# A change to a kernel

A Trainium2 kernel in Tile for eight cores. Each change is traced through the code before it is run; then its result is given, and at the end why.

## The inputs

From the reference program:

~~~python
kernel_name = 'mk_recurrent_d1_jaxref_r4_f56dfe'
_drawn_inputs = setup_float32
def setup_float32(seed: int=0):
    np.random.seed(seed)
    _w = jnp.asarray
    def _L0_attn_setup():
        import jax, jax.numpy as jnp
        import numpy as np
        HEADS = 16
        key = jax.random.key(0)
        ks = jax.random.split(key, 5)
        B, T, D = (2, 512, 512)
        s = 0.02
        return {'x': jax.random.normal(ks[0], (B, T, D), dtype=jnp.float32), 'Wq': jax.random.normal(ks[1], (D, D), dtype=jnp.float32) * s, 'Wk': jax.random.normal(ks[2], (D, D), dtype=jnp.float32) * s, 'Wv': jax.random.normal(ks[3], (D, D), dtype=jnp.float32) * s, 'Wo': jax.random.normal(ks[4], (D, D), dtype=jnp.float32) * s}
    _L0_attn_in = _L0_attn_setup()
    def _L0_ffn_setup():
        import jax, jax.numpy as jnp
        import numpy as np
        LN_EPS = 1e-05
        Q_EPS = 1e-05
        def ternary_quantize(w):
            scale = jnp.mean(jnp.abs(w))
            return jnp.clip(jnp.round(w / (scale + Q_EPS)), -1.0, 1.0)
        def layernorm(x, gamma, beta):
            mu = jnp.mean(x, axis=-1, keepdims=True)
            var = jnp.mean(jnp.square(x - mu), axis=-1, keepdims=True)
            return (x - mu) * jax.lax.rsqrt(var + LN_EPS) * gamma + beta
        key = jax.random.key(0)
        k_x, k_w = jax.random.split(key)
        B, S, D_IN, D_OUT = (4, 512, 512, 512)
        x = jax.random.normal(k_x, (B, S, D_IN), dtype=jnp.float32)
        std = np.sqrt(2.0 / D_OUT).astype(np.float32)
        weight = jax.random.normal(k_w, (D_OUT, D_IN), dtype=jnp.float32) * std
        bias = jnp.zeros((D_OUT,), dtype=jnp.float32)
        ln_gamma = jnp.ones((D_IN,), dtype=jnp.float32)
        ln_beta = jnp.zeros((D_IN,), dtype=jnp.float32)
        return {'x': x, 'weight': weight, 'bias': bias, 'ln_gamma': ln_gamma, 'ln_beta': ln_beta}
    _L0_ffn_in = _L0_ffn_setup()
    _d = {'L0_attn_x': _L0_attn_in['x'], 'L0_attn_Wq': _L0_attn_in['Wq'], 'L0_attn_Wk': _L0_attn_in['Wk'], 'L0_attn_Wv': _L0_attn_in['Wv'], 'L0_attn_Wo': _L0_attn_in['Wo'], 'L0_ffn_weight': _L0_ffn_in['weight'], 'L0_ffn_bias': _L0_ffn_in['bias'], 'L0_ffn_ln_gamma': _L0_ffn_in['ln_gamma'], 'L0_ffn_ln_beta': _L0_ffn_in['ln_beta']}
    _x0 = _d['L0_attn_x']
    _d['L0_attn_x'] = jax.random.normal(jax.random.fold_in(jax.random.key(0), 1), (2, 2048, 512), dtype=_x0.dtype)
    del _x0
    return _d
def setup_float32(seed=0):
    import zlib
    import numpy as np
    out = dict(_drawn_inputs(seed))
    spreads = {'L0_ffn_bias': (0.0, 0.8), 'L0_ffn_ln_gamma': (1.0, 0.6), 'L0_ffn_ln_beta': (0.0, 0.8)}
    factors = {'L0_attn_Wq': 8.0, 'L0_attn_Wk': 8.0}
    for name, (base, spread) in spreads.items():
        noise = np.random.default_rng([zlib.crc32(name.encode()), seed]).standard_normal(out[name].shape)
        drawn = base * np.exp(spread * noise) if base else spread * noise
        out[name] = jnp.asarray(drawn.astype(out[name].dtype))
    for name, factor in factors.items():
        out[name] = (out[name] * factor).astype(out[name].dtype)
    return out
def setup_inputs():
    return {k: jnp.asarray(v).astype(jnp.bfloat16) for k, v in setup_float32(0).items()}
~~~

## The kernel

This version passes the check below.

~~~python
from concourse import bass, mybir
from concourse.replica_groups import get_cc_xor_peer_info
ACT = mybir.ActivationFunctionType
OP = mybir.AluOpType
BF = mybir.dt.bfloat16
F32 = mybir.dt.float32
ENG = mybir.EngineType
N_CORES = 8
GROUPS = [list(range(N_CORES))]
T = 2048
D = 512
P = 128
NT = T // P
DH = 32
CW = 48
VW = 4 * CW
SCALE = 1.0 / (T ** 0.5)
EPS = 1e-5
CHUNKS = [(0, 256), (256, 512), (768, 512), (1280, 512), (1792, 256)]
OWN_TILES = [[0, 4], [1], [2], [3]]
W = 256
NS = T // W
ACT_EVAC = (0, 1)
BG = 0.85
DIRECT = 5
def input_shard_spec():
    eight = ("core_a", "core_b", "hbm")
    return {
        "L0_attn_x": ("core_a", None, None),
        "L0_attn_Wq": (None, eight),
        "L0_attn_Wk": (None, eight),
        "L0_attn_Wv": (None, eight),
    }
def kernel(tc, ins, outs):
    nc = tc.nc
    x, out = ins["L0_attn_x"], outs[0]
    pid = nc.sync.partition_id()
    grp = nc.sync.snap(pid % 4)
    with (
        tc.sbuf_pool(name="const", bufs=1) as cst,
        tc.sbuf_pool(name="data", bufs=1) as dat,
        tc.sbuf_pool(name="work", bufs=2) as wrk,
        tc.sbuf_pool(name="probs", bufs=12) as prb,
        tc.sbuf_pool(name="hold", bufs=5) as hld,
        tc.psum_pool(name="ps_s", bufs=3) as ps_s,
        tc.psum_pool(name="ps_a", bufs=1) as ps_a,
        tc.psum_pool(name="ps_m", bufs=1) as ps_m,
    ):
        def bank(shape, dt, name):
            return ps_m.tile(shape, dt, name=name, tag="bank")
        def evac(on_act, dst, src):
            if on_act:
                nc.scalar.copy(dst, src)
            else:
                nc.vector.tensor_copy(dst, src)
        def own_of(i):
            k = next(k for k, m in enumerate(OWN_TILES) if i in m)
            r0 = sum(CHUNKS[m][1] // 4 for m in OWN_TILES[k] if m < i)
            return k, r0, CHUNKS[i][1] // 4
        xown = [dat.tile([P, D], BF, name=f"xown{k}") for k in range(4)]
        ends = x[:, :, :].rearrange("o (q r) d -> (o q) r d", r=256)[0:8:7, bass.ds(grp * 64, 64), :]
        nc.sync.dma_start(out=xown[0][:], in_=ends)
        for i in (1, 2, 3):
            t0, w = CHUNKS[i]
            src = x[0:1, t0:t0 + w, :][:, bass.ds(grp * P, P), :].rearrange("o p d -> (o p) d")
            nc.sync.dma_start(out=xown[i][:], in_=src)
        wsb = {}
        for name in ("Wk", "Wq", "Wv"):
            w = cst.tile([P, 4, 64], BF, name=f"w_{name}")
            nc.scalar.dma_start(out=w[:], in_=ins[f"L0_attn_{name}"][:, :].rearrange("(k p) c -> p k c", p=P))
            wsb[name] = w
        fw = cst.tile([P, 4, D], BF, name="fw")
        nc.sync.dma_start(out=fw[:], in_=ins["L0_ffn_weight"][:, :].rearrange("(k p) c -> p k c", p=P))
        wo = cst.tile([P, 4, D], BF, name="wo")
        gb = cst.tile([8, P], BF, name="gb")
        brow = cst.tile([1, D], BF, name="brow")
        def late_loads():
            nc.sync.dma_start(out=gb[0:4, :], in_=ins["L0_ffn_ln_gamma"][:].rearrange("(k p) -> k p", p=P))
            nc.sync.dma_start(out=gb[4:8, :], in_=ins["L0_ffn_ln_beta"][:].rearrange("(k p) -> k p", p=P))
            nc.sync.dma_start(out=brow[:], in_=ins["L0_ffn_bias"][:].rearrange("(o d) -> o d", o=1))
            nc.sync.dma_start(out=wo[:], in_=ins["L0_attn_Wo"][:, :].rearrange("(k p) c -> p k c", p=P))
        half = cst.tile([P, 4], F32, name="half")
        nc.gpsimd.memset(half[:], -0.5)
        idn = cst.tile([P, P], BF, name="idn")
        nc.gpsimd.memset(idn[:], 1.0)
        nc.gpsimd.affine_select(out=idn[:], in_=idn[:], pattern=[[-1, P]], base=0, channel_multiplier=1,
                                compare_op=OP.is_equal, fill=0.0)
        ones = cst.tile([1, P], BF, name="ones")
        nc.vector.memset(ones[:], 1.0)
        warm = cst.tile([1, 1], F32, name="warm")
        nc.scalar.activation(warm[:], half[0:1, 0:1], ACT.Exp)
        V = cst.tile([P, NT, VW], BF, name="V")
        fil = cst.tile([P, D], BF, name="fil")
        nc.vector.memset(fil[:], 0.0)
        ones_f = cst.tile([P, P], F32, name="ones_f")
        hot = cst.tile([P, 80], BF, name="hot")
        ind = cst.tile([64, NT], BF, name="ind")
        def late_constants():
            nc.gpsimd.memset(V[:].rearrange("p j (c e) -> p (j c) e", e=CW)[:, :, DH:CW], 1.0)
            nc.gpsimd.memset(ones_f[:], 1.0)
            nc.gpsimd.memset(hot[:], 0.0)
            nc.gpsimd.memset(hot[:, 15:48:32], 1.0)
            nc.gpsimd.memset(ind[:], 1.0)
            for m in (0, 32):
                d = ind[m:m + 32, :]
                nc.gpsimd.affine_select(out=d, in_=d, pattern=[[-1, NT]], base=-1, channel_multiplier=1,
                                        compare_op=OP.is_ge, fill=0.0)
        def spin(n):
            ps = bank([P, D], F32, "spin")
            for _ in range(n):
                nc.tensor.matmul(ps[:], lhsT=fil[:, 0:P], rhs=fil[:], start=True, stop=True)
        stt = [cst.tile([P, 6], F32, name=f"st{k}") for k in range(4)]
        mv = [cst.tile([P, 2], F32, name=f"mv{k}") for k in range(4)]
        rs = [cst.tile([P, 1], F32, name=f"rs{k}") for k in range(4)]
        xn = [dat.tile([P, D], BF, name=f"xn{k}") for k in range(4)]
        xoT = [dat.tile([P, 4, P], BF, name=f"xoT{k}") for k in range(4)]
        def stats(k):
            nc.vector.bn_stats(stt[k][:], xown[k][:])
            nc.vector.bn_aggr(mv[k][:], stt[k][:])
            nc.vector.tensor_scalar_add(rs[k][:], mv[k][:, 1:2], EPS)
            nc.gpsimd.tensor_tensor(rs[k][:], rs[k][:], half[:, 0:1], op=OP.pow)
        def norm(k):
            nc.vector.tensor_scalar(xn[k][:], xown[k][:], mv[k][:, 0:1], rs[k][:, 0:1], OP.subtract, OP.mult)
        def tr_own(k):
            tp = bank([P, 4, P], BF, "tp")
            for d in range(4):
                nc.tensor.transpose(tp[:, d, :], xn[k][:, d * P:(d + 1) * P], idn[:])
            yield 0.3
            evac(True, xoT[k][:], tp[:])
        def send(dst, src, **pattern):
            cc, sems = link
            sem = sems.pop(0)
            inc = cc.remote_dma_broadcast_einops(dst, src, remote_sem=sem, **pattern)
            cc.wait_inc(sem, inc, acquire=[dst])
        def gather(got, rows):
            cc, sems = link
            sem = sems.pop(0)
            for arm in tc.SwitchCoreId([ENG.Pool], n=128):
                rank = arm.logical % N_CORES
                to = [get_cc_xor_peer_info(arm.logical ^ rank ^ r, r, node_id_4=arm.node_id_4) for r in range(N_CORES)]
                if rank:
                    cc.remote_dma(got[rows, rank, :], got[rows, 0, :], remote_sem=sem, pid=to[rank].peer_pid,
                                  routing_id=to[rank].peer_routing_id, dma_engine_mask=to[rank].peer_dma_mask)
                else:
                    total = sum(bin(to[r].peer_dma_mask).count("1") for r in range(1, N_CORES))
                    cc.wait_inc(sem, total, acquire=[got[rows, :, :]])
        xg = [dat.tile([P, N_CORES, 4, w // 4], BF, name=f"xg{i}") for i, (t0, w) in enumerate(CHUNKS)]
        def share(i):
            k, r0, n = own_of(i)
            send(xg[i][:], xoT[k][:, :, r0:r0 + n], repeat="R p k f -> S p R k f")
        qT, kT = {}, {}
        def proj_kq(i, name):
            t0, w = CHUNKS[i]
            ps = bank([P, 4, w // 4], F32, "proj")
            for k in range(4):
                for b in range(2):
                    nc.tensor.matmul(ps[64 * b:64 * b + 64, :, :], lhsT=wsb[name][:, k, :],
                                     rhs=xg[i][:, 4 * b:4 * b + 4, k, :], start=k == 0, stop=k == 3,
                                     tile_position=(0, 64 * b), skip_group_check=True)
                yield w * 0.00055
            src = ps[:].rearrange("p g f -> p (g f)")
            if name == "Wk":
                kT[i] = dat.tile([P, w], BF, name=f"k{i}")
                evac(i in ACT_EVAC, kT[i][:], src)
            else:
                qT[i] = dat.tile([P, w], BF, name=f"q{i}")
                evac(i == 1, qT[i][:], src)
        def proj_v(i, part=0):
            t0, w = CHUNKS[i]
            n = w // 4
            per = P // n
            ps = bank([P, 2, 2, 64], F32, "vps")
            for a in range(2):
                for b in range(2):
                    for k in range(4):
                        for u in range(per):
                            g = (2 * part + a) * per + u
                            nc.tensor.matmul(ps[u * n:(u + 1) * n, a, b, :], lhsT=xg[i][:, 4 * b + g, k, :],
                                             rhs=wsb["Wv"][:, k, :], start=k == 0, stop=k == 3,
                                             tile_position=(0, u * n), skip_group_check=True)
                    yield 0.16
            j = t0 // P + 2 * part
            dst = V[:, j:j + 2, :].rearrange("p j (c e) -> p (j c) e", e=CW)[:, :, 0:DH]
            nc.vector.tensor_scalar_mul(dst, ps[:].rearrange("p a b (h e) -> p (a b h) e", e=DH), 0.5)
        def key_tile(j):
            for i, (t0, w) in enumerate(CHUNKS):
                if t0 <= j * P < t0 + w:
                    return i, (j * P - t0) // P
        mine = [dat.tile([P, 2, w], BF, name=f"mine{i}") for i, (t0, w) in enumerate(CHUNKS)]
        acc, probs, held, onorm = {}, {}, {}, {}
        def make_bins(c):
            full = [(j, 0, W) for j in range(2 * c)]
            bins = [[(2 * c, 0, W), (2 * c + 1, P, W - P)]]
            return bins + [full[k:k + 2] for k in range(0, len(full), 2)]
        BINS = [make_bins(c) for c in range(NS)]
        def scores(c, q):
            t0 = c * W
            b = BINS[c][q]
            ip, ia = key_tile(t0 // P)
            sc = [ps_s.tile([P, 2, 512], F32, name="sc") for h in range(2)]
            at = 0
            for (j, off, n) in b:
                kp, ka = key_tile(j)
                for g in range(4):
                    r = slice(32 * g, 32 * g + 32)
                    nc.tensor.matmul(sc[g % 2][:, g // 2, at:at + n], lhsT=kT[kp][r, ka * P:(ka + 1) * P],
                                     rhs=qT[ip][r, ia * P + off:ia * P + off + n], start=True, stop=True,
                                     tile_position=(32 * g, 0))
                at += n
            for h in range(2):
                pt = prb.tile([P, 2, 512], BF, name="pt")
                nc.scalar.activation(pt[:, :, 0:at], sc[h][:, :, 0:at], ACT.Exp, scale=SCALE)
                at2 = 0
                for (j, off, n) in b:
                    if j * P >= t0:
                        d = pt[:, :, at2:at2 + P]
                        nc.gpsimd.affine_select(out=d, in_=d, pattern=[[0, 2], [1, P]], base=0,
                                                channel_multiplier=-1, compare_op=OP.is_ge, fill=1.0)
                    at2 += n
                probs[c, q, h] = pt
        def masked(dst, j, start):
            dst = dst.rearrange("p (c e) -> p c e", e=CW)[:, :, 0:DH + 1]
            nc.tensor.matmul(dst, lhsT=ind[:, j:j + 1].broadcast_to([64, P]), rhs=vtot[:], start=start, stop=True,
                             skip_group_check=True)
        def values(c, q):
            b = BINS[c][q]
            last = q == len(BINS[c]) - 1
            if q == 0:
                acc[c] = ps_a.tile([P, 2 * VW], F32, name="acc")
            if last and c >= DIRECT:
                for a in range(2):
                    masked(acc[c][:, a * VW:(a + 1) * VW], 2 * c + a, False)
            start = q == 0
            for h in range(2):
                pt = probs.pop((c, q, h))
                at = 0
                for z, (j, off, n) in enumerate(b):
                    for bt in range(2):
                        g = 2 * bt + h
                        for a in range(off // P, 2):
                            c0 = a * VW + g * CW
                            s0 = at + a * P - off
                            nc.tensor.matmul(acc[c][:, c0:c0 + CW], lhsT=pt[:, bt, s0:s0 + P],
                                             rhs=V[:, j, g * CW:(g + 1) * CW], start=start,
                                             stop=last and h == 1 and z == len(b) - 1, skip_group_check=True)
                            start = False
                    at += n
            if last:
                if c >= DIRECT:
                    normalise(c, acc.pop(c)[:])
                else:
                    held[c] = hld.tile([P, 2 * VW], F32, name="held")
                    nc.vector.tensor_copy(held[c][:], acc.pop(c)[:])
        def add_masked(c):
            ps = bank([P, 2 * VW], F32, "mps")
            for a in range(2):
                masked(ps[:, a * VW:(a + 1) * VW], 2 * c + a, True)
            yield 0.25
            h = held.pop(c)
            hz = h[:].rearrange("p (c e) -> p c e", e=CW)[:, :, 0:DH + 1]
            mz = ps[:].rearrange("p (c e) -> p c e", e=CW)[:, :, 0:DH + 1]
            nc.vector.tensor_tensor(hz, hz, mz, OP.add)
            normalise(c, h[:])
        def normalise(c, src):
            i, a0 = key_tile(2 * c)
            s = src.rearrange("p (c e) -> p c e", e=CW)
            rec = wrk.tile([P, 8], F32, name="rec")
            nc.vector.reciprocal(rec[:].unsqueeze(2), s[:, :, DH:DH + 1])
            if i not in onorm:
                onorm[i] = dat.tile([P, CHUNKS[i][1] // P, 2, 2, 64], BF, name=f"o{i}")
            o = onorm[i][:, a0:a0 + 2, :, :, :].rearrange("p a b u e -> p (a b) u e")
            nc.vector.tensor_tensor(o[:, :, 0, :].rearrange("p c (h e) -> p c h e", e=DH),
                                    s[:, :, 0:DH].rearrange("p (c h) e -> p c h e", h=2),
                                    rec[:].rearrange("p (c h) -> p c h", h=2).unsqueeze(3)
                                    .broadcast_to([P, 4, 2, DH]), OP.mult)
            nc.vector.tensor_copy(o[:, :, 1, :], o[:, :, 0, :])
        recvs = [dat.tile([P, N_CORES, w // 4], BF, name=f"recv{i}") for i, (t0, w) in enumerate(CHUNKS)]
        gots = [dat.tile([P, N_CORES, D], BF, name=f"got{k}") for k in range(4)]
        def swap(i):
            t0, w = CHUNKS[i]
            n = w // 4
            o = onorm.pop(i)
            tp = bank([P, 2, w], BF, "tp")
            for a in range(w // P):
                for b in range(2):
                    nc.tensor.transpose(tp[:, b, a * P:(a + 1) * P], o[:, a, b, :, :].rearrange("p u e -> p (u e)"), idn[:])
                yield 0.16
            nc.vector.tensor_copy(mine[i][:], tp[:])
            send(recvs[i][:], mine[i][:].rearrange("p b (g f) -> p (b g) f", f=n), rearrange="R p S f -> S p R f")
        vtot = cst.tile([64, 4, DH + 1], BF, name="vtot")
        def tile_sums():
            ps = bank([64, 4, DH + 1], F32, "vs")
            for j in range(NT):
                nc.tensor.matmul(ps[:], lhsT=hot[:, 15 - j:79 - j], rhs=V[:, j, :].rearrange("p (c e) -> p c e", e=CW)[:, :, 0:DH + 1],
                                 start=j == 0, stop=j == NT - 1)
                if j % 4 == 3:
                    yield 0.4
            nc.vector.tensor_copy(vtot[:], ps[:])
            nc.vector.tensor_tensor(vtot[32:64, :, :], ps[32:64, :, :], vtot[32:64, :, :], OP.subtract)
        wqT = cst.tile([P, 4, D], BF, name="wqT")
        wgT = cst.tile([P, 4, D], BF, name="wgT")
        gbT = cst.tile([P, 8], F32, name="gbT")
        betaB = cst.tile([P, 4, P], BF, name="betaB")
        bias2 = cst.tile([P, D], F32, name="bias2")
        wqn = cst.tile([P, 4, D], BF, name="wqn")
        tot = cst.tile([P, 1], F32, name="tot")
        cc2 = cst.tile([P, 4], F32, name="cc2")
        fwf = fw[:].rearrange("p k c -> p (k c)")
        def weight_sum():
            nc.scalar.activation(wqn[:].rearrange("p k c -> p (k c)"), fwf, ACT.Abs, accum_out=tot[:])
        def quantize():
            ps = bank([P, 1], F32, "totp")
            nc.tensor.matmul(ps[:], lhsT=ones_f[:], rhs=tot[:], start=True, stop=True)
            thr = cst.tile([P, 2], F32, name="thr")
            c = 0.5 / (D * D)
            nc.vector.tensor_scalar(thr[:, 0:1], ps[:], c, 0.5 * EPS, OP.mult, OP.add)
            nc.vector.tensor_scalar(thr[:, 1:2], ps[:], -c, -0.5 * EPS, OP.mult, OP.add)
            lo = cst.tile([P, 4 * D], BF, name="lo")
            nc.vector.tensor_scalar(lo[:], fwf, thr[:, 1:2], None, OP.is_lt)
            wqf = wqn[:].rearrange("p k c -> p (k c)")
            nc.vector.tensor_scalar(wqf, fwf, thr[:, 0:1], None, OP.is_gt)
            nc.vector.tensor_tensor(wqf, wqf, lo[:], OP.subtract)
        def gate_terms():
            tg = bank([P, 8], BF, "tg")
            nc.tensor.transpose(tg[:], gb[:], idn[0:8, 0:8])
            yield 0.1
            nc.vector.tensor_copy(gbT[:], tg[:])
            nc.vector.tensor_copy(betaB[:], gbT[:, 4:8].unsqueeze(2).broadcast_to([P, 4, P]))
            den = cst.tile([P, 4], F32, name="den2")
            for k in range(4):
                nc.vector.tensor_scalar(den[:, k:k + 1], mv[k][:, 1:2], 1.0 + EPS, EPS * EPS, OP.mult, OP.add)
            nc.vector.reciprocal(den[:], den[:])
            for k in range(4):
                nc.vector.scalar_tensor_tensor(cc2[:, k:k + 1], mv[k][:, 1:2], EPS, den[:, k:k + 1],
                                               op0=OP.add, op1=OP.mult)
            root = cst.tile([P, 4], F32, name="root")
            nc.gpsimd.memset(root[:], 0.5)
            nc.gpsimd.tensor_tensor(cc2[:], cc2[:], root[:], op=OP.pow)
        def quant_tr(k0):
            tp = bank([P, 2, D], BF, "tp")
            for k in range(2):
                for a in range(4):
                    nc.tensor.transpose(tp[:, k, a * P:(a + 1) * P], wqn[:, a, (k0 + k) * P:(k0 + k + 1) * P], idn[:])
                yield 0.3
            nc.vector.tensor_copy(wqT[:, k0:k0 + 2, :], tp[:])
        def gate_bias():
            ps = bank([P, D], F32, "bps")
            nc.tensor.matmul(ps[:], lhsT=ones[:], rhs=brow[:], start=True, stop=False)
            for k in range(4):
                nc.tensor.matmul(ps[:], lhsT=betaB[:, k, :], rhs=wqT[:, k, :], start=False, stop=k == 3)
                yield 0.27
            nc.vector.tensor_copy(bias2[:], ps[:])
            for k in range(4):
                nc.vector.tensor_scalar(wgT[:, k, :], wqT[:, k, :], gbT[:, k:k + 1], None, OP.mult)
        gate = [cst.tile([P, D], F32, name=f"gate{k}") for k in range(4)]
        def make_gate(a):
            ps = bank([P, D], F32, "hps")
            for k in range(4):
                nc.tensor.matmul(ps[:], lhsT=xoT[a][:, k, :], rhs=wgT[:, k, :], start=k == 0, stop=k == 3)
                yield 0.27
            h = wrk.tile([P, D], F32, name="h")
            nc.vector.scalar_tensor_tensor(h[:], ps[:], cc2[:, a:a + 1], bias2[:], op0=OP.mult, op1=OP.add)
            th = wrk.tile([P, D], F32, name="th")
            nc.scalar.activation(th[:], h[:], ACT.Tanh, scale=0.5)
            nc.vector.scalar_tensor_tensor(gate[a][:], th[:], 1.0, h[:], op0=OP.add, op1=OP.mult)
        def deliver(i):
            t0, w = CHUNKS[i]
            own, r0, n = own_of(i)
            rows = slice(r0, r0 + n)
            recv, got = recvs[i], gots[own]
            pairs = recv[64:P, :, :].rearrange("p (k u) f -> p k u f", u=2)
            nc.vector.tensor_copy(pairs[:, :, 0, :], pairs[:, :, 1, :])
            ps = bank([P, D], F32, "ops")
            for k in range(4):
                nc.tensor.matmul(ps[rows, :], lhsT=recv[:, 2 * k, :], rhs=wo[:, k, :], start=k == 0, stop=k == 3,
                                 tile_position=(0, r0), skip_group_check=True)
                yield 0.27
            sg = wrk.tile([P, D], F32, name="sg")
            nc.vector.tensor_tensor(sg[rows, :], ps[rows, :], gate[own][rows, :], OP.mult)
            nc.vector.tensor_tensor(got[rows, 0, :], sg[rows, :], xown[own][rows, :], OP.add)
            gather(got, rows)
            for b in range(2):
                dst = out[b, t0:t0 + w, :].rearrange("(g i) d -> i g d", g=4)
                nc.sync.dma_start(out=dst, in_=got[rows, 4 * b:4 * b + 4, :])
        order = [(c, q) for c in range(NS) for q in range(len(BINS[c]))]
        tasks, done, state = [], set(), {"now": 0, "budget": 0.0, "cur": None}
        def task(name, at, f, *a):
            tasks.append((name, at, f, a))
        def call(f):
            f()
            return iter(())
        def step():
            if state["cur"] is None:
                for t in tasks:
                    if t[1] <= state["now"]:
                        tasks.remove(t)
                        state["cur"] = (t[0], t[2](*t[3]))
                        break
                else:
                    return False
            name, gen = state["cur"]
            try:
                state["budget"] -= next(gen)
            except StopIteration:
                done.add(name)
                state["cur"] = None
                return False
            return True
        def background():
            state["budget"] = min(state["budget"] + BG, BG)
            while state["budget"] > 0 and step():
                pass
        def finished(*names):
            for n in names:
                while n not in done:
                    if state["cur"] is None:
                        t = next(t for t in tasks if t[0] == n)
                        tasks.remove(t)
                        state["cur"] = (t[0], t[2](*t[3]))
                    step()
                if state["cur"] and state["cur"][0] == n:
                    state["cur"] = None
        def run(*gens):
            for g in gens:
                for _ in g:
                    pass
        task("v1", 1, proj_v, 1, 0)
        task("v1b", 1, proj_v, 1, 1)
        task("k2", 2, proj_kq, 2, "Wk")
        task("q2", 2, proj_kq, 2, "Wq")
        task("v2", 3, proj_v, 2, 0)
        task("v2b", 3, proj_v, 2, 1)
        task("qa", 4, quant_tr, 0)
        task("qb", 4, quant_tr, 2)
        task("gt", 5, gate_terms)
        task("k3", 7, proj_kq, 3, "Wk")
        task("q3", 7, proj_kq, 3, "Wq")
        task("v3", 8, proj_v, 3, 0)
        task("v3b", 8, proj_v, 3, 1)
        task("v4", 9, proj_v, 4)
        task("sums", 10, tile_sums)
        task("gb", 10, gate_bias)
        task("m0", 12, add_masked, 0)
        task("m1", 12, add_masked, 1)
        task("m2", 12, add_masked, 2)
        task("s0", 12, swap, 0)
        task("g0", 12, make_gate, 0)
        task("s1", 14, swap, 1)
        task("k4", 15, proj_kq, 4, "Wk")
        task("g1", 15, make_gate, 1)
        task("m3", 16, add_masked, 3)
        task("d0", 17, deliver, 0)
        task("m4", 18, add_masked, 4)
        task("d1", 18, deliver, 1)
        task("s2", 19, swap, 2)
        task("q4", 19, proj_kq, 4, "Wq")
        task("g2", 20, make_gate, 2)
        task("d2", 22, deliver, 2)
        task("g3", 23, make_gate, 3)
        task("s3", 30, swap, 3)
        task("d3", 32, deliver, 3)
        blank = [gots[k][:, r, :] for k in range(4) for r in range(1, N_CORES)]
        queue = []
        def attend():
            c, q = queue.pop(0)
            i, a = key_tile(2 * c)
            if q == 0:
                finished(*(n for n in (f"v{i}" if a < 2 else f"v{i}b",) if n not in done and i))
            if c >= DIRECT and q == len(BINS[c]) - 1:
                finished("sums")
            values(c, q)
        link = [None, None]
        shared = [t[:] for t in (*xg, *recvs, *gots)]
        with (
            tc.manual_schedule(engines={ENG.PE, ENG.DVE, ENG.Activation, ENG.Pool}),
            tc.collective(replica_groups=GROUPS, shared_outs=shared, sems=15) as cc,
        ):
            link[:] = cc, list(cc.sems)
            late_constants()
            spin(14)
            stats(0)
            stats(1)
            norm(0)
            run(tr_own(0))
            share(0)
            norm(1)
            run(tr_own(1))
            share(1)
            spin(7)
            weight_sum()
            stats(2)
            stats(3)
            norm(2)
            norm(3)
            run(proj_kq(0, "Wk"), proj_kq(0, "Wq"), tr_own(2))
            share(2)
            late_loads()
            for z, (c, q) in enumerate(order):
                state["now"] = z
                i, a = key_tile(2 * c)
                if q == 0 and a == 0 and i > 1:
                    finished(f"k{i}", f"q{i}")
                scores(c, q)
                queue.append((c, q))
                if z == 0:
                    run(proj_kq(1, "Wk"), proj_kq(1, "Wq"), tr_own(3))
                    share(3)
                    share(4)
                    run(proj_v(0))
                    quantize()
                if len(queue) > 2:
                    attend()
                for _ in range(3):
                    if blank and z > 1:
                        nc.vector.memset(blank.pop(), 0.0)
                background()
            state["now"] += 1
            while queue:
                attend()
                background()
            finished(*(t[0] for t in list(tasks)))
            run(swap(4), deliver(4))
~~~

## The check

Each version is built for the chip and then run in the instruction-level simulator with its race detector on. The run must end, and the outputs must be finite and agree with the reference within bounds. A version can fail by a data race, a semaphore race, a deadlock, NaN or inf, wrong values, a read of memory that it has not written, or a refusal by the build. The simulator fills memory that was never written with NaN and refuses most reads of bytes that still belong to an earlier tile. Tile gives a tile its slot at its first write; tiles of one tag take their slots in the order in which the code first writes them, while other ready work may be reordered; a deadlock over slots is found when the kernel is built.

## Change 1, to the kernel above

~~~diff
--- before.py
+++ after.py
@@ -20,8 +20,6 @@
 OWN_TILES = [[0, 4], [1], [2], [3]]
 W = 256
 NS = T // W
-ACT_EVAC = (0, 1)
-BG = 0.85
 DIRECT = 5
 def input_shard_spec():
     eight = ("core_a", "core_b", "hbm")
@@ -149,43 +147,39 @@
             k, r0, n = own_of(i)
             send(xg[i][:], xoT[k][:, :, r0:r0 + n], repeat="R p k f -> S p R k f")
         qT, kT = {}, {}
-        def proj_kq(i, name):
-            t0, w = CHUNKS[i]
-            ps = bank([P, 4, w // 4], F32, "proj")
+        def place(c):
+            i = next(i for i, (t0, w) in enumerate(CHUNKS) if t0 <= c * W < t0 + w)
+            n = CHUNKS[i][1] // 4
+            return i, (c * W - CHUNKS[i][0]) // n, W // n
+        def proj_kq(c, name, ps=None, on_act=False):
+            i, g0, ng = place(c)
+            if ps is None:
+                ps = bank([P, W], F32, "proj")[:]
+            pz = ps.rearrange("p (g f) -> p g f", g=ng)
             for k in range(4):
                 for b in range(2):
-                    nc.tensor.matmul(ps[64 * b:64 * b + 64, :, :], lhsT=wsb[name][:, k, :],
-                                     rhs=xg[i][:, 4 * b:4 * b + 4, k, :], start=k == 0, stop=k == 3,
+                    nc.tensor.matmul(pz[64 * b:64 * b + 64, :, :], lhsT=wsb[name][:, k, :],
+                                     rhs=xg[i][:, 4 * b + g0:4 * b + g0 + ng, k, :], start=k == 0, stop=k == 3,
                                      tile_position=(0, 64 * b), skip_group_check=True)
-                yield w * 0.00055
-            src = ps[:].rearrange("p g f -> p (g f)")
-            if name == "Wk":
-                kT[i] = dat.tile([P, w], BF, name=f"k{i}")
-                evac(i in ACT_EVAC, kT[i][:], src)
-            else:
-                qT[i] = dat.tile([P, w], BF, name=f"q{i}")
-                evac(i == 1, qT[i][:], src)
-        def proj_v(i, part=0):
-            t0, w = CHUNKS[i]
-            n = w // 4
-            per = P // n
-            ps = bank([P, 2, 2, 64], F32, "vps")
-            for a in range(2):
-                for b in range(2):
-                    for k in range(4):
-                        for u in range(per):
-                            g = (2 * part + a) * per + u
-                            nc.tensor.matmul(ps[u * n:(u + 1) * n, a, b, :], lhsT=xg[i][:, 4 * b + g, k, :],
-                                             rhs=wsb["Wv"][:, k, :], start=k == 0, stop=k == 3,
-                                             tile_position=(0, u * n), skip_group_check=True)
-                    yield 0.16
-            j = t0 // P + 2 * part
-            dst = V[:, j:j + 2, :].rearrange("p j (c e) -> p (j c) e", e=CW)[:, :, 0:DH]
-            nc.vector.tensor_scalar_mul(dst, ps[:].rearrange("p a b (h e) -> p (a b h) e", e=DH), 0.5)
-        def key_tile(j):
-            for i, (t0, w) in enumerate(CHUNKS):
-                if t0 <= j * P < t0 + w:
-                    return i, (j * P - t0) // P
+                yield W * 0.00055
+            to = kT if name == "Wk" else qT
+            to[c] = dat.tile([P, W], BF, name=f"{name}{c}")
+            evac(on_act, to[c][:], ps)
+        def proj_v(j):
+            i, g0, ng = place(j // 2)
+            per = ng // 2
+            n = P // per
+            ps = bank([P, 2, 64], F32, "vps")
+            for b in range(2):
+                for k in range(4):
+                    for u in range(per):
+                        g = g0 + (j % 2) * per + u
+                        nc.tensor.matmul(ps[u * n:(u + 1) * n, b, :], lhsT=xg[i][:, 4 * b + g, k, :],
+                                         rhs=wsb["Wv"][:, k, :], start=k == 0, stop=k == 3,
+                                         tile_position=(0, u * n), skip_group_check=True)
+                yield 0.16
+            dst = V[:, j, :].rearrange("p (c e) -> p c e", e=CW)[:, :, 0:DH]
+            nc.vector.tensor_scalar_mul(dst, ps[:].rearrange("p b (h e) -> p (b h) e", e=DH), 0.5)
         mine = [dat.tile([P, 2, w], BF, name=f"mine{i}") for i, (t0, w) in enumerate(CHUNKS)]
         acc, probs, held, onorm = {}, {}, {}, {}
         def make_bins(c):
@@ -196,15 +190,13 @@
         def scores(c, q):
             t0 = c * W
             b = BINS[c][q]
-            ip, ia = key_tile(t0 // P)
             sc = [ps_s.tile([P, 2, 512], F32, name="sc") for h in range(2)]
             at = 0
             for (j, off, n) in b:
-                kp, ka = key_tile(j)
                 for g in range(4):
                     r = slice(32 * g, 32 * g + 32)
-                    nc.tensor.matmul(sc[g % 2][:, g // 2, at:at + n], lhsT=kT[kp][r, ka * P:(ka + 1) * P],
-                                     rhs=qT[ip][r, ia * P + off:ia * P + off + n], start=True, stop=True,
+                    nc.tensor.matmul(sc[g % 2][:, g // 2, at:at + n], lhsT=kT[j // 2][r, j % 2 * P:(j % 2 + 1) * P],
+                                     rhs=qT[c][r, off:off + n], start=True, stop=True,
                                      tile_position=(32 * g, 0))
                 at += n
             for h in range(2):
@@ -262,13 +254,11 @@
             nc.vector.tensor_tensor(hz, hz, mz, OP.add)
             normalise(c, h[:])
         def normalise(c, src):
-            i, a0 = key_tile(2 * c)
             s = src.rearrange("p (c e) -> p c e", e=CW)
             rec = wrk.tile([P, 8], F32, name="rec")
             nc.vector.reciprocal(rec[:].unsqueeze(2), s[:, :, DH:DH + 1])
-            if i not in onorm:
-                onorm[i] = dat.tile([P, CHUNKS[i][1] // P, 2, 2, 64], BF, name=f"o{i}")
-            o = onorm[i][:, a0:a0 + 2, :, :, :].rearrange("p a b u e -> p (a b) u e")
+            onorm[c] = dat.tile([P, 2, 2, 2, 64], BF, name=f"o{c}")
+            o = onorm[c][:].rearrange("p a b u e -> p (a b) u e")
             nc.vector.tensor_tensor(o[:, :, 0, :].rearrange("p c (h e) -> p c h e", e=DH),
                                     s[:, :, 0:DH].rearrange("p (c h) e -> p c h e", h=2),
                                     rec[:].rearrange("p (c h) -> p c h", h=2).unsqueeze(3)
@@ -276,17 +266,19 @@
             nc.vector.tensor_copy(o[:, :, 1, :], o[:, :, 0, :])
         recvs = [dat.tile([P, N_CORES, w // 4], BF, name=f"recv{i}") for i, (t0, w) in enumerate(CHUNKS)]
         gots = [dat.tile([P, N_CORES, D], BF, name=f"got{k}") for k in range(4)]
-        def swap(i):
-            t0, w = CHUNKS[i]
-            n = w // 4
-            o = onorm.pop(i)
-            tp = bank([P, 2, w], BF, "tp")
-            for a in range(w // P):
+        def swap(c):
+            i, g0, ng = place(c)
+            w = CHUNKS[i][1]
+            o = onorm.pop(c)
+            tp = bank([P, 2, W], BF, "tp")
+            for a in range(2):
                 for b in range(2):
                     nc.tensor.transpose(tp[:, b, a * P:(a + 1) * P], o[:, a, b, :, :].rearrange("p u e -> p (u e)"), idn[:])
                 yield 0.16
-            nc.vector.tensor_copy(mine[i][:], tp[:])
-            send(recvs[i][:], mine[i][:].rearrange("p b (g f) -> p (b g) f", f=n), rearrange="R p S f -> S p R f")
+            at = c * W - CHUNKS[i][0]
+            nc.vector.tensor_copy(mine[i][:, :, at:at + W], tp[:])
+            if at + W == w:
+                send(recvs[i][:], mine[i][:].rearrange("p b (g f) -> p (b g) f", f=w // 4), rearrange="R p S f -> S p R f")
         vtot = cst.tile([64, 4, DH + 1], BF, name="vtot")
         def tile_sums():
             ps = bank([64, 4, DH + 1], F32, "vs")
@@ -315,11 +307,12 @@
             c = 0.5 / (D * D)
             nc.vector.tensor_scalar(thr[:, 0:1], ps[:], c, 0.5 * EPS, OP.mult, OP.add)
             nc.vector.tensor_scalar(thr[:, 1:2], ps[:], -c, -0.5 * EPS, OP.mult, OP.add)
-            lo = cst.tile([P, 4 * D], BF, name="lo")
-            nc.vector.tensor_scalar(lo[:], fwf, thr[:, 1:2], None, OP.is_lt)
-            wqf = wqn[:].rearrange("p k c -> p (k c)")
-            nc.vector.tensor_scalar(wqf, fwf, thr[:, 0:1], None, OP.is_gt)
-            nc.vector.tensor_tensor(wqf, wqf, lo[:], OP.subtract)
+            yield 0.2
+            for k in range(4):
+                lo = wrk.tile([P, D], BF, name="lo")
+                nc.vector.tensor_scalar(lo[:], fw[:, k, :], thr[:, 1:2], None, OP.is_lt)
+                nc.vector.scalar_tensor_tensor(wqn[:, k, :], fw[:, k, :], thr[:, 0:1], lo[:], op0=OP.is_gt, op1=OP.subtract)
+                yield None
         def gate_terms():
             tg = bank([P, 8], BF, "tg")
             nc.tensor.transpose(tg[:], gb[:], idn[0:8, 0:8])
@@ -336,136 +329,142 @@
             root = cst.tile([P, 4], F32, name="root")
             nc.gpsimd.memset(root[:], 0.5)
             nc.gpsimd.tensor_tensor(cc2[:], cc2[:], root[:], op=OP.pow)
-        def quant_tr(k0):
-            tp = bank([P, 2, D], BF, "tp")
-            for k in range(2):
-                for a in range(4):
-                    nc.tensor.transpose(tp[:, k, a * P:(a + 1) * P], wqn[:, a, (k0 + k) * P:(k0 + k + 1) * P], idn[:])
-                yield 0.3
-            nc.vector.tensor_copy(wqT[:, k0:k0 + 2, :], tp[:])
-        def gate_bias():
-            ps = bank([P, D], F32, "bps")
-            nc.tensor.matmul(ps[:], lhsT=ones[:], rhs=brow[:], start=True, stop=False)
-            for k in range(4):
-                nc.tensor.matmul(ps[:], lhsT=betaB[:, k, :], rhs=wqT[:, k, :], start=False, stop=k == 3)
-                yield 0.27
-            nc.vector.tensor_copy(bias2[:], ps[:])
-            for k in range(4):
-                nc.vector.tensor_scalar(wgT[:, k, :], wqT[:, k, :], gbT[:, k:k + 1], None, OP.mult)
+        def quant_tr(k):
+            tp = bank([P, D], BF, "tp")
+            for a in range(4):
+                nc.tensor.transpose(tp[:, a * P:(a + 1) * P], wqn[:, a, k * P:(k + 1) * P], idn[:])
+            yield 0.3
+            nc.vector.tensor_copy(wqT[:, k, :], tp[:])
+            nc.vector.tensor_scalar(wgT[:, k, :], wqT[:, k, :], gbT[:, k:k + 1], None, OP.mult)
+        def gate_bias(z):
+            cols = slice(z * 256, (z + 1) * 256)
+            ps = bank([P, 256], F32, "bps")
+            nc.tensor.matmul(ps[:], lhsT=ones[:], rhs=brow[:, cols], start=True, stop=False)
+            for k in range(4):
+                nc.tensor.matmul(ps[:], lhsT=betaB[:, k, :], rhs=wqT[:, k, cols], start=False, stop=k == 3)
+            yield 0.5
+            nc.vector.tensor_copy(bias2[:, cols], ps[:])
         gate = [cst.tile([P, D], F32, name=f"gate{k}") for k in range(4)]
-        def make_gate(a):
-            ps = bank([P, D], F32, "hps")
-            for k in range(4):
-                nc.tensor.matmul(ps[:], lhsT=xoT[a][:, k, :], rhs=wgT[:, k, :], start=k == 0, stop=k == 3)
-                yield 0.27
-            h = wrk.tile([P, D], F32, name="h")
-            nc.vector.scalar_tensor_tensor(h[:], ps[:], cc2[:, a:a + 1], bias2[:], op0=OP.mult, op1=OP.add)
-            th = wrk.tile([P, D], F32, name="th")
-            nc.scalar.activation(th[:], h[:], ACT.Tanh, scale=0.5)
-            nc.vector.scalar_tensor_tensor(gate[a][:], th[:], 1.0, h[:], op0=OP.add, op1=OP.mult)
-        def deliver(i):
+        hs = {}
+        def make_gate(a, z):
+            cols = slice(z * 256, (z + 1) * 256)
+            ps = bank([P, 256], F32, "hps")
+            for k in range(4):
+                nc.tensor.matmul(ps[:], lhsT=xoT[a][:, k, :], rhs=wgT[:, k, cols], start=k == 0, stop=k == 3)
+            yield 0.5
+            if z == 0:
+                hs[a] = wrk.tile([P, D], F32, name="h")
+            nc.vector.scalar_tensor_tensor(hs[a][:, cols], ps[:], cc2[:, a:a + 1], bias2[:, cols], op0=OP.mult, op1=OP.add)
+            if z:
+                th = wrk.tile([P, D], F32, name="th")
+                nc.scalar.activation(th[:], hs[a][:], ACT.Tanh, scale=0.5)
+                yield None
+                yield None
+                nc.vector.scalar_tensor_tensor(gate[a][:], th[:], 1.0, hs[a][:], op0=OP.add, op1=OP.mult)
+        def deliver(i, z):
             t0, w = CHUNKS[i]
             own, r0, n = own_of(i)
             rows = slice(r0, r0 + n)
+            cols = slice(z * 256, (z + 1) * 256)
             recv, got = recvs[i], gots[own]
-            pairs = recv[64:P, :, :].rearrange("p (k u) f -> p k u f", u=2)
-            nc.vector.tensor_copy(pairs[:, :, 0, :], pairs[:, :, 1, :])
-            ps = bank([P, D], F32, "ops")
-            for k in range(4):
-                nc.tensor.matmul(ps[rows, :], lhsT=recv[:, 2 * k, :], rhs=wo[:, k, :], start=k == 0, stop=k == 3,
+            if z == 0:
+                pairs = recv[64:P, :, :].rearrange("p (k u) f -> p k u f", u=2)
+                nc.vector.tensor_copy(pairs[:, :, 0, :], pairs[:, :, 1, :])
+            ps = bank([P, 256], F32, "ops")
+            for k in range(4):
+                nc.tensor.matmul(ps[rows, :], lhsT=recv[:, 2 * k, :], rhs=wo[:, k, cols], start=k == 0, stop=k == 3,
                                  tile_position=(0, r0), skip_group_check=True)
-                yield 0.27
-            sg = wrk.tile([P, D], F32, name="sg")
-            nc.vector.tensor_tensor(sg[rows, :], ps[rows, :], gate[own][rows, :], OP.mult)
-            nc.vector.tensor_tensor(got[rows, 0, :], sg[rows, :], xown[own][rows, :], OP.add)
+            yield 0.5
+            sg = wrk.tile([P, 256], F32, name="sg")
+            nc.vector.tensor_tensor(sg[rows, :], ps[rows, :], gate[own][rows, cols], OP.mult)
+            nc.vector.tensor_tensor(got[rows, 0, cols], sg[rows, :], xown[own][rows, cols], OP.add)
+            if z == 0:
+                return
             gather(got, rows)
             for b in range(2):
                 dst = out[b, t0:t0 + w, :].rearrange("(g i) d -> i g d", g=4)
                 nc.sync.dma_start(out=dst, in_=got[rows, 4 * b:4 * b + 4, :])
         order = [(c, q) for c in range(NS) for q in range(len(BINS[c]))]
-        tasks, done, state = [], set(), {"now": 0, "budget": 0.0, "cur": None}
-        def task(name, at, f, *a):
+        tasks, done, state = [], set(), {"now": 0, "cur": None}
+        def task(at, name, f, *a):
             tasks.append((name, at, f, a))
-        def call(f):
-            f()
-            return iter(())
-        def step():
+        def start(t):
+            tasks.remove(t)
+            state["cur"] = (t[0], t[2](*t[3]))
+        def piece():
             if state["cur"] is None:
-                for t in tasks:
-                    if t[1] <= state["now"]:
-                        tasks.remove(t)
-                        state["cur"] = (t[0], t[2](*t[3]))
-                        break
-                else:
-                    return False
+                t = next((t for t in tasks if t[1] <= state["now"]), None)
+                if t is None:
+                    return
+                start(t)
             name, gen = state["cur"]
-            try:
-                state["budget"] -= next(gen)
-            except StopIteration:
-                done.add(name)
-                state["cur"] = None
-                return False
-            return True
-        def background():
-            state["budget"] = min(state["budget"] + BG, BG)
-            while state["budget"] > 0 and step():
-                pass
-        def finished(*names):
-            for n in names:
-                while n not in done:
-                    if state["cur"] is None:
-                        t = next(t for t in tasks if t[0] == n)
-                        tasks.remove(t)
-                        state["cur"] = (t[0], t[2](*t[3]))
-                    step()
-                if state["cur"] and state["cur"][0] == n:
-                    state["cur"] = None
+            for cost in gen:
+                if cost is None:
+                    return
+            done.add(name)
+            state["cur"] = None
+        def finished(name):
+            while name not in done:
+                if state["cur"] is None:
+                    start(next(t for t in tasks if t[0] == name))
+                piece()
         def run(*gens):
             for g in gens:
                 for _ in g:
                     pass
-        task("v1", 1, proj_v, 1, 0)
-        task("v1b", 1, proj_v, 1, 1)
-        task("k2", 2, proj_kq, 2, "Wk")
-        task("q2", 2, proj_kq, 2, "Wq")
-        task("v2", 3, proj_v, 2, 0)
-        task("v2b", 3, proj_v, 2, 1)
-        task("qa", 4, quant_tr, 0)
-        task("qb", 4, quant_tr, 2)
-        task("gt", 5, gate_terms)
-        task("k3", 7, proj_kq, 3, "Wk")
-        task("q3", 7, proj_kq, 3, "Wq")
-        task("v3", 8, proj_v, 3, 0)
-        task("v3b", 8, proj_v, 3, 1)
-        task("v4", 9, proj_v, 4)
-        task("sums", 10, tile_sums)
-        task("gb", 10, gate_bias)
-        task("m0", 12, add_masked, 0)
-        task("m1", 12, add_masked, 1)
-        task("m2", 12, add_masked, 2)
-        task("s0", 12, swap, 0)
-        task("g0", 12, make_gate, 0)
-        task("s1", 14, swap, 1)
-        task("k4", 15, proj_kq, 4, "Wk")
-        task("g1", 15, make_gate, 1)
-        task("m3", 16, add_masked, 3)
-        task("d0", 17, deliver, 0)
-        task("m4", 18, add_masked, 4)
-        task("d1", 18, deliver, 1)
-        task("s2", 19, swap, 2)
-        task("q4", 19, proj_kq, 4, "Wq")
-        task("g2", 20, make_gate, 2)
-        task("d2", 22, deliver, 2)
-        task("g3", 23, make_gate, 3)
-        task("s3", 30, swap, 3)
-        task("d3", 32, deliver, 3)
-        blank = [gots[k][:, r, :] for k in range(4) for r in range(1, N_CORES)]
+        for j in (2, 3):
+            task(0, f"v{j}", proj_v, j)
+        for n in ("Wk", "Wq"):
+            task(1, f"{n}2", proj_kq, 2, n)
+        for j in (4, 5):
+            task(1, f"v{j}", proj_v, j)
+        for c in (3, 4):
+            for n in ("Wk", "Wq"):
+                task(3, f"{n}{c}", proj_kq, c, n)
+        for j in (6, 7, 8, 9):
+            task(4, f"v{j}", proj_v, j)
+        task(5, "qz", quantize)
+        for c in (5, 6):
+            for n in ("Wk", "Wq"):
+                task(6, f"{n}{c}", proj_kq, c, n)
+        for j in range(10, 16):
+            task(7, f"v{j}", proj_v, j)
+        task(8, "gt", gate_terms)
+        task(8, "sums", tile_sums)
+        for c in (0, 1, 2):
+            task(10, f"m{c}", add_masked, c)
+            task(10, f"s{c}", swap, c)
+        for k in range(4):
+            task(10, f"qt{k}", quant_tr, k)
+        for z in range(2):
+            task(12, f"gb{z}", gate_bias, z)
+        for z in range(2):
+            task(12, f"g0{z}", make_gate, 0, z)
+        for z in range(2):
+            task(13, f"d0{z}", deliver, 0, z)
+        for z in range(2):
+            task(12, f"g1{z}", make_gate, 1, z)
+        for z in range(2):
+            task(13, f"d1{z}", deliver, 1, z)
+        for c in (3, 4):
+            task(17, f"m{c}", add_masked, c)
+            task(17, f"s{c}", swap, c)
+        for a in (2, 3):
+            for z in range(2):
+                task(17, f"g{a}{z}", make_gate, a, z)
+        for n in ("Wk", "Wq"):
+            task(20, f"{n}7", proj_kq, 7, n)
+        for z in range(2):
+            task(20, f"d2{z}", deliver, 2, z)
+        task(23, "s5", swap, 5)
+        task(30, "s6", swap, 6)
+        for z in range(2):
+            task(33, f"d3{z}", deliver, 3, z)
         queue = []
         def attend():
             c, q = queue.pop(0)
-            i, a = key_tile(2 * c)
-            if q == 0:
-                finished(*(n for n in (f"v{i}" if a < 2 else f"v{i}b",) if n not in done and i))
+            for j in {j for j, _, _ in BINS[c][q]} & set(range(2, NT)):
+                finished(f"v{j}")
             if c >= DIRECT and q == len(BINS[c]) - 1:
                 finished("sums")
             values(c, q)
@@ -492,31 +491,36 @@
             stats(3)
             norm(2)
             norm(3)
-            run(proj_kq(0, "Wk"), proj_kq(0, "Wq"), tr_own(2))
+            u = ps_s.tile([P, 2, 512], F32, name="sc")
+            run(proj_kq(0, "Wk", u[:, 0, 0:W], True), proj_kq(0, "Wq", u[:, 1, 0:W]), tr_own(2))
             share(2)
             late_loads()
+            for k in range(4):
+                nc.sync.dma_start(out=gots[k][:, 1:N_CORES, :], in_=fil[:].unsqueeze(1).broadcast_to([P, N_CORES - 1, D]))
             for z, (c, q) in enumerate(order):
                 state["now"] = z
-                i, a = key_tile(2 * c)
-                if q == 0 and a == 0 and i > 1:
-                    finished(f"k{i}", f"q{i}")
+                if z == 9:
+                    for g in gots:
+                        nc.vector.memset(g[:, 1, 0:1], 0.0)
+                if q == 0 and c > 1:
+                    finished(f"Wk{c}")
+                    finished(f"Wq{c}")
                 scores(c, q)
                 queue.append((c, q))
                 if z == 0:
-                    run(proj_kq(1, "Wk"), proj_kq(1, "Wq"), tr_own(3))
+                    u = ps_s.tile([P, 2, 512], F32, name="sc")
+                    run(proj_kq(1, "Wk", u[:, 0, 0:W]), proj_kq(1, "Wq", u[:, 1, 0:W], True), tr_own(3))
                     share(3)
                     share(4)
-                    run(proj_v(0))
-                    quantize()
+                    run(proj_v(0), proj_v(1))
+                    continue
+                piece()
                 if len(queue) > 2:
                     attend()
-                for _ in range(3):
-                    if blank and z > 1:
-                        nc.vector.memset(blank.pop(), 0.0)
-                background()
-            state["now"] += 1
+                piece()
             while queue:
+                piece()
                 attend()
-                background()
-            finished(*(t[0] for t in list(tasks)))
-            run(swap(4), deliver(4))
+            for t in list(tasks):
+                finished(t[0])
+            run(swap(7), deliver(4, 0), deliver(4, 1))
~~~

### Trace

1. Hunks in order.
- Constants: `ACT_EVAC` and `BG` go.
- `proj_kq` works per 256-column block c via `place`, into tiles `Wk{c}`/`Wq{c}`, and may take a given PSUM view.
- `proj_v(j)` works per key tile.
- `scores` indexes `kT[j // 2]` and `qT[c]`.
- `normalise` makes `onorm[c]`; `swap(c)` fills part of `mine[i]` and sends on the last part.
- `quantize` becomes a generator with `lo` in `wrk`.
- `quant_tr`, `gate_bias`, `make_gate` and `deliver` are split; `sg` shrinks.
- The scheduler uses `piece`; the task list is new.
- Main: two `u` tiles named "sc", four DMAs from `fil` into `gots`, tiny memsets at z == 9, and two pieces per trip.

2. `place`. c=0 gives (0, 0, 4), n=64. c=1 gives (1, 0, 2), n=128. c=2 gives (1, 2, 2). c=3,4 give chunk 2 with g0 0,2; c=5,6 chunk 3; c=7 gives (4, 0, 4). `pz` is [P, ng, n] = 256 columns, and rhs `4*b+g0 : 4*b+g0+ng` matches and stays under 8. The b halves write partitions 0-63 and 64-127, so `start` of one clears only its own quadrants.

3. `proj_v`. For j=0, per=2 and n=64: g=0,1 into rows 0-63 and 64-127; j=1 takes g=2,3. For j=5, c=2, g0=2, per=1: g=3. For j=15, c=7: g=2,3. The b=0 group ends before b=1 starts in that bank, and clearing bits leaves data (the Trainium skill, PSUM page). The destination `V[:, j, :]`, e=48, first 32 columns, is [P,4,32], as is the source. Columns 32:48 still come from `late_constants`.

4. PSUM space and slots. "sc" tiles are 2 banks, 3 slots, 6 banks; `acc` 1, `bank` 1: 8. Both `u` tiles carry name "sc", as the tiles in `scores` do. Could the slot wait cycle? u0 takes the first slot, scores(0,0) the other two, and u1 needs u0's two evacuations. Those read matmuls issued earlier and precede the exps on ACT and everything later on DVE. No cycle. Each half of `u` is its own 2 KiB bank, so ACT reading half 0 while PE writes half 1 is no collision.

5. Trip numbers: c starts at z = 0, 1, 3, 6, 10, 15, 21, 28; the last is z=35. Pieces by hand:
- z1 v2,v3; z2 Wk2,Wq2; z3 v4,v5; z4 Wk3,Wq3; z5 Wk4,Wq4; z6 v6,v7; z7 v8,v9.
- z8 to the first piece of z10 is `qz` (five pieces); then Wk5; z11 Wq5,Wk6; z12 Wq6,v10; z13 v11,v12; z14 v13,v14; z15 v15,gt; z16 sums,m0.
- z17 s0,m1; z18 s1,m2; z19 s2,qt0; z20 qt1,qt2; z21 qt3,gb0; z22 gb1,g00; g01 takes three pieces through z24, then d00; z25 d01,g10; g11 then d10 by z27.
- z28 forces Wk7,Wq7, then d11,m3; z29 s3,m4; z30 s4,g20; z31 to z34 the rest of the gates, then d20; z35 d21,s5; drain s6,d30, finally d31.

6. Does `sums` read an unwritten V tile? `finished("sums")` starts it directly, without v15. It is first demanded when (5,5) is attended at z22; v15 ran at z15 and sums at z16. V is complete by then.

7. Do `scores` and `values` see their inputs? At z=21 c=6 has Wk6 from z11; at z=28 c=7 is forced. Lower blocks are already made. `attend` lags by two, and `finished(f"v{j}")` covers each bin's j from 2; 0 and 1 are run at z=0.

8. Is a paused generator skipped over with the one `bank` slot held? Only `quantize` and `make_gate` yield None, both after the last read of `ps`. `finished` drains `cur` first. At the end `cur` is None after d30, and the remaining list is run.

9. Gate chain. gt at z15 writes `gbT` and `betaB` before `quant_tr` reads `gbT` at z19. `gate_bias` needs all four `wqT`: z21. `hs[a]` is written in z=0 and z=1 halves before the Tanh reads all 512. `gate[0]` is written at z24 ahead of d00; `gate[1]` before d10, `gate[2]`, `gate[3]` before d20 and d30; deliver(4) uses `gate[0]`. The quantizer computes (fw > t) − (fw < −t), the same ternary value. `wqn` was written by the Abs activation and is overwritten in full.

10. Swap. `onorm[c]` exists before s{c}: c=5 normalised at z22, s5 at z35; c=6 at z29, s6 later; c=7 in the drain. m0..m4 precede their swaps. Sends occur at c=0,2,4,6,7, when `at + W == w`, by which time both halves of `mine` are filled: s1 before s2, s3 before s4, s5 before s6. d1 comes after s2 and d2 after s4. Semaphores popped: 5 shares, 5 swaps, 5 gathers = 15. Every core pops in the same order. `held` needs five slots for c=0..4, and there are five.

11. `deliver`. z=0 does the pairs copy, 256 columns of `got` row 0 and returns; z=1 writes the other 256 and gathers. Rows of i=4 are 64-127 with tile position 64. `sg`, `gate`, `xown` and `got` all start at the same partition, so two-input DVE operands share a quadrant.

12. The riskiest place: zeros now come by DMA, `out=gots[k][:, 1:N_CORES, :]`, while peers later write those bytes remotely. Could a peer's `remote_dma` be unordered with this core's zero DMA? Queue order proves nothing between these two DMAs. `nc.vector.memset(g[:, 1, 0:1], 0.0)` at z=9 overlaps each DMA's destination, so DVE waits for its full completion. DVE then reaches `tensor_copy(mine[0]...)` at z17, whose send is what a peer must receive before its d00 and gather. The same holds for later chunks. Chain: DMA, memset, copy, send, peer wait, remote write; ordered. The local output DMA reads rows 4b..4b+3, all blanked or received. The source `fil` was zeroed by DVE, is never rewritten, and a source may repeat. Rows 0 are not touched by the blanks, so no clash with `got[rows, 0, cols]`.

13. Cross-core waits: all cores trace the same order. Rank 0's wait in gather i needs only peers' deliver i, which depends on swaps already sent. No cycle.

14. Names and space: `key_tile`, `BG`, `ACT_EVAC` and `call` have no reader left. `values` keeps its own local `start`. SBUF shrinks: `lo` 4 KiB becomes 2×1 KiB, and `sg` halves; k/q/o totals are equal.

15. Weighing: no fault was met. The riskiest access is the zero DMA into shared `gots`, closed by the z == 9 memset ahead of the first swap. Residual doubt lies in how the builder treats a DMA write to a shared tile inside the collective, which the printed lines do not show. The forecast is a pass.

Verdict before the run: it passes the check (chance of passing: 84 in 100).

### Result

The version passed the check.

## Why change 1 passed

A near version failed with a data race:

~~~text
concourse.bass_interp.WorkerRaceCondition: Worker process crashed during simulation: 1 (exit code 1)
Worker 1 raised bass_rust.RaceCondition: Multi-core race on got0_189: prior op issued by core 0, current op issued by core 7 (detected on core 0)
WRITE(got0_189) without proper synchronization with prior op WRITE(got0_189) that updates DMAHW4_88 to 32, but this WRITE only waited on DMAHW4_88 >= 16. The prior op is SDMA packets on HWDGE queue of SP (qSPDynamicHW) engines 0,1,2,3,4,5,6,7,8,9,10,11,12,13,14,15 (#9 on engine 0).
[cut]
~~~

From that version to this one:

~~~diff
--- before.py
+++ after.py
@@ -500,4 +500,7 @@
             for z, (c, q) in enumerate(order):
                 state["now"] = z
+                if z == 9:
+                    for g in gots:
+                        nc.vector.memset(g[:, 1, 0:1], 0.0)
                 if q == 0 and c > 1:
                     finished(f"Wk{c}")
~~~

The weakest place is the zero fill of `gots`. The parent kernel blanked these rows with 28 DVE memsets, three per trip from z=2, which ended at z=11, before any `swap`. Change 1 replaces them with four sync-queue DMAs, while cores of non-zero rank later write rows 1 to 7 of a peer's `got` in `gather`.

Nothing in a remote write waits for the receiver's own DMA. The line that restores the order is `nc.vector.memset(g[:, 1, 0:1], 0.0)` at z == 9. It overwrites bytes of each zero DMA, so DVE waits for that DMA's completion. On the manually ordered DVE it precedes the copy into `mine[0]` in `swap(0)` at z=17. That copy feeds the send that each peer needs before its `deliver`, and so before its `gather`.

The near version lacks exactly this loop. Its message names a write of `got0_189` issued by core 7, against a prior core 0 write on the SP queue that raises `DMAHW4_88` to 32, with only 16 waited for. That is the fill DMA of `gots[0]` against the gather. The deciding rule agrees with the Trainium skill's DMA page: a DMA's data counts as landed only at its full completion count, and the semaphore is the ordering available.

The trace in hindsight. Step 12 decided it. It asked whether a peer's `remote_dma` could be unordered with the local zero DMA, and followed DMA, memset, copy, send, peer receipt and remote write in order; the near version's race confirms that the memset is the needed link. Recounted and found right: the block starts 0, 1, 3, 6, 10, 15, 21, 28, the pieces per trip, 15 semaphores, 8 PSUM banks, and `sums` at z16 before its first demand at z22. No step that the verdict rests on is false; only step 12's "all blanked or received" omits index 0 of `got`, which each core computes itself in `deliver`. Step 15's doubt, how the builder treats a DMA write to a shared tile inside the collective, rested on unprinted behaviour; the pass settles it for the checker, not for a chip (not run).

To carry over. When local memsets of a buffer that peers write remotely are replaced by DMAs, look for an instruction that waits for each DMA's full completion and precedes, on the same ordered engine, the data whose send lets the peers write.
